# A change to a kernel

A Trainium2 kernel in raw Bass. Each change is traced through the code before it is run; then its result is given, and at the end why.

## The inputs

From the reference program:

~~~python
kernel_name = 'mk_macaron_d1_jaxref_r4_7d5bcb'
_drawn_inputs = setup_inputs
def setup_inputs(seed: int=0):
    np.random.seed(seed)
    _w = jnp.asarray
    def _L0_attn_setup():
        import jax, jax.numpy as jnp
        import numpy as np
        LOCAL_RADIUS = 127
        TOKENS_PER_BLOCK = 16
        NEG = -1000000000.0
        def _concat_3_blocks(x):
            p = jnp.pad(x, [(0, 0), (1, 1), (0, 0), (0, 0), (0, 0)])
            return jnp.concatenate([p[:, :-2], p[:, 1:-1], p[:, 2:]], axis=2)
        def _softmax_with_extra_logit(x, axis=-1):
            m = jnp.maximum(jax.lax.stop_gradient(x.max(axis, keepdims=True)), 0)
            unnorm = jnp.exp(x - m)
            denom = unnorm.sum(axis, keepdims=True) + jnp.exp(-m)
            return unnorm / denom
        key = jax.random.key(seed)
        ks = jax.random.split(key, 5)
        B, L, D, H, dh = (2, 1024, 256, 16, 64)
        return {'x': jax.random.normal(ks[0], (B, L, D), jnp.float32), 'Wq': jax.random.normal(ks[1], (D, H, dh), jnp.float32) * 0.02, 'Wk': jax.random.normal(ks[2], (D, H, dh), jnp.float32) * 0.02, 'Wv': jax.random.normal(ks[3], (D, H, dh), jnp.float32) * 0.02, 'Wo': jax.random.normal(ks[4], (H, dh, D), jnp.float32) * 0.02}
    _L0_attn_in = _L0_attn_setup()
    def _L0_ffn_setup():
        import jax, jax.numpy as jnp
        import numpy as np
        EPS = 1e-08
        def _ternary_linear(x, w):
            alpha = jnp.mean(jnp.abs(w))
            w_t = jnp.sign(w) * (jnp.abs(w) > 0.5 * alpha).astype(w.dtype)
            w_q = w + jax.lax.stop_gradient(w_t - w)
            d = x.shape[-1]
            rms = jnp.sqrt(jnp.sum(x * x, axis=-1, keepdims=True)) / jnp.sqrt(jnp.asarray(d, x.dtype))
            x_norm = x / (rms + EPS)
            return jnp.einsum('bsd,fd->bsf', x_norm, w_q)
        key = jax.random.key(seed)
        k1, k2, k3 = jax.random.split(key, 3)
        d_model, d_ff = (256, 1024)
        B, S = (4, 1024)
        x = jax.random.normal(k1, (B, S, d_model), dtype=jnp.float32)
        w_up = jax.random.normal(k2, (d_ff, d_model), dtype=jnp.float32) * 0.02
        w_down = jax.random.normal(k3, (d_model, d_ff), dtype=jnp.float32) * 0.02
        return {'x': x, 'w_up': w_up, 'w_down': w_down}
    _L0_ffn_in = _L0_ffn_setup()
    _d = {'L0_attn_x': _L0_attn_in['x'], 'L0_attn_Wq': _L0_attn_in['Wq'], 'L0_attn_Wk': _L0_attn_in['Wk'], 'L0_attn_Wv': _L0_attn_in['Wv'], 'L0_attn_Wo': _L0_attn_in['Wo'], 'L0_ffn_w_up': _L0_ffn_in['w_up'], 'L0_ffn_w_down': _L0_ffn_in['w_down']}
    _x0 = _d['L0_attn_x']
    _d['L0_attn_x'] = jax.random.normal(jax.random.fold_in(jax.random.key(seed), 1), (4, 2048, 256), dtype=_x0.dtype)
    del _x0
    return _d
def setup_inputs(seed=0):
    import zlib
    import numpy as np
    out = dict(_drawn_inputs(seed))
    spreads = {}
    factors = {'L0_attn_Wq': 2.959, 'L0_attn_Wk': 3.139}
    for name, (base, spread) in spreads.items():
        noise = np.random.default_rng([zlib.crc32(name.encode()), seed]).standard_normal(out[name].shape)
        drawn = base * np.exp(spread * noise) if base else spread * noise
        out[name] = jnp.asarray(drawn.astype(out[name].dtype))
    for name, factor in factors.items():
        out[name] = (out[name] * factor).astype(out[name].dtype)
    return out
~~~

## The kernel

This version passes the check below. Parts that the changes do not touch are left out, as marked.

~~~python
import concourse.bass as bass
import numpy as np
from concourse import mybir
from contextlib import ExitStack
F32 = mybir.dt.float32
# ... lines 6 to 11 stand in the diff
AX_XY = mybir.AxisListType.XY
RMAX = bass.bass_isa.ReduceOp.max
RADD = bass.bass_isa.ReduceOp.add
P = 128
D = 256
KD = D // P
FF = 1024
NF = FF // P
H, DH = 16, 64
HD = H * DH
NPAIR = H // 2
BATCH, SEQ = 4, 2048
NBLK = BATCH * SEQ // P
BLK_PER_BATCH = SEQ // P
TB = 4
TOK = TB * P
NTILE = NBLK // TB
GROUP = 16
GPB = P // GROUP
LN_EPS = 1e-5
RMS_EPS = 1e-8
# ... lines 33 to 38 stand in the diff
        def sb(name, shape, dt):
            return ctx.enter_context(nc.sbuf_tensor(name, shape, dt))
        self.x = sb("x_resident", [P, FRONT + NBLK + BEHIND, D], F32)
        self.w_up = sb("w_up_ternary_T", [P, KD, FF], F16)
        self.w_down = sb("w_down_ternary_T", [P, NF, D], F16)
# ... lines 44 to 50 stand in the diff
        self.qk_scale = sb("qk_scale", [P, 1], F32)
        self.neg_qk_scale = sb("neg_qk_scale", [P, 1], F32)
        self.vo_scale = sb("vo_scale", [P, 1], F32)
    def block(self, n):
        return self.x[:, FRONT + n, :] if isinstance(n, int) else self.x[:, bass.ds(n + FRONT, 1), :].rearrange("p a d -> p (a d)")
def prepare(nc, w, x_in, wq, wk, wv, wo, w_up, w_down):
    with ExitStack() as ctx:
        def sb(name, shape, dt):
            return ctx.enter_context(nc.sbuf_tensor(name, shape, dt))
        def sem(name):
            return ctx.enter_context(nc.semaphore(name))
# ... lines 62 to 64 left out
        tern_up = sb("tern_up", [P, NF, D], F16)
        tern_down = sb("tern_down", [P, KD, FF], F16)
        positive = sb("positive", [P, NF * D], F16)
# ... lines 68 to 75 left out
        turned = [ctx.enter_context(nc.psum_tensor(f"turned{i}", [P, 4, P], F16)) for i in range(2)]
        up_loaded, down_loaded, raw_loaded = sem("up_loaded"), sem("down_loaded"), [sem(f"raw_{n}_loaded") for n in "qkvo"]
        x_loaded = sem("first_x_loaded")
        pool_step, consts_ready = sem("pool_step"), sem("consts_ready")
# ... lines 80 to 100 left out
        def _(pool):
            for t in (w.ident32, w.ident16, w.mask):
                nc.gpsimd.memset(t[:], 0.0).then_inc(pool_step, 1)
            nc.gpsimd.memset(w.group16[:], 1.0).then_inc(pool_step, 1)
            pool.wait_ge(pool_step, 4)
            for t in (w.ident32, w.ident16):
                nc.gpsimd.affine_select(out=t[:], in_=t[:], compare_op=ALU.not_equal, fill=1.0, base=0,
                                        pattern=[[-1, P]], channel_multiplier=1).then_inc(consts_ready, 1)
            nc.gpsimd.affine_select(out=w.group16[:], in_=w.group16[:], compare_op=ALU.is_ge, fill=0.0,
                                    base=0, pattern=[[-GROUP, GPB]], channel_multiplier=1).then_inc(pool_step, 1)
            pool.wait_ge(pool_step, 5)
# ... lines 112 to 122 stand in the diff
            nc.gpsimd.partition_all_reduce(wmax_all[:], wmax[:], P, RMAX).then_inc(wmax_everywhere, 1)
        @block.vector
        def _(dve):
            steps = [0]
            def step(ins):
                steps[0] += 1
                ins.then_inc(dve_step, 1)
# ... lines 130 to 144 left out
            for n, (src, dst) in enumerate(((raw_up, tern_up), (raw_down, tern_down))):
# ... lines 146 to 148 left out
                nc.vector.scalar_tensor_tensor(out=flat_out, in0=flat_in, scalar=thr[:, n:n + 1], in1=positive[:],
                                               op0=ALU.is_gt, op1=ALU.subtract).then_inc(tern_ready, 1)
# ... lines 151 to 161 left out
            step(nc.vector.scalar_tensor_tensor(out=w.qk_scale[:], in0=pow2[:, 0:1], scalar=DH ** -0.5,
                                                in1=pow2[:, 1:2], op0=ALU.mult, op1=ALU.mult))
            nc.vector.tensor_scalar(w.neg_qk_scale[:], w.qk_scale[:], -1.0, None, ALU.mult)
            nc.vector.tensor_tensor(w.vo_scale[:], pow2[:, 2:3], pow2[:, 3:4], ALU.mult)
            for n, dst in enumerate([*w.wqkv, w.wo]):
                flat = dst[:].rearrange("p s a b -> p s (a b)")
                dve.wait_ge(high_ready, n + 1)
                nc.vector.scalar_tensor_tensor(out=flat[:, LO], in0=raw[n][:], scalar=inv2[:, n:n + 1],
# ... lines 170 to 176 stand in the diff
                    pe.wait_ge(turn_copied, n - 1)
                for j in range(4):
                    m = (4 * n + j) % 16
                    if n < 4:
                        k, f = divmod(m, NF)
                        src = tern_up[:, f, k * P:(k + 1) * P]
                    else:
                        f, k = divmod(m, KD)
                        src = tern_down[:, k, f * P:(f + 1) * P]
                    last = nc.tensor.transpose(turned[n % 2][:, j, :], src, w.ident16[:])
                last.then_inc(turn_done, 1)
        @block.scalar
        def _(act):
            up = w.w_up[:].rearrange("p k f -> p (k f)")
            down = w.w_down[:].rearrange("p f d -> p (f d)")
            for n in range(8):
                act.wait_ge(turn_done, n + 1)
                dst = (up if n < 4 else down)[:, (n % 4) * 512:(n % 4 + 1) * 512]
                nc.scalar.activation(dst, turned[n % 2][:].rearrange("p a b -> p (a b)"),
                                     ACT.Copy).then_inc(turn_copied, 1)
            act.wait_ge(inv2_ready, 1)
            for n, dst in enumerate([*w.wqkv, w.wo]):
                nc.scalar.activation(dst[:, HI].rearrange("p a b -> p (a b)"), raw[n][:], ACT.Copy,
                                     scale=inv2[:, n:n + 1]).then_inc(high_ready, 1)
def ffn_phase(nc, w, x_in=None, out=None):
    first = x_in is not None
    tag = "a" if first else "c"
    with ExitStack() as ctx:
        def sb(name, shape, dt):
            return ctx.enter_context(nc.sbuf_tensor(f"{name}_{tag}", shape, dt))
        def psum(name, shape, dt=F32):
            return ctx.enter_context(nc.psum_tensor(f"{name}_{tag}", shape, dt))
        def sem(name):
            return ctx.enter_context(nc.semaphore(f"{name}_{tag}"))
# ... lines 211 to 219 left out
        xt = [[sb(f"xT{s}{b}", [P, KD, TOK], F16) for b in range(2)] for s in "hl"]
        h = sb("h", [P, NF, TOK], F32)
        hs = [[sb(f"h{s}{b}", [P, NF, TOK], F16) for b in range(2)] for s in "hl"]
# ... lines 223 to 235 left out
        xn2s = [sb(f"x_normed2{s}", [P, TB, D], F16) for s in "hl"]
# ... lines 237 to 245 left out
        turned, xhi_ready, xlo_ready = sem("turned"), sem("xhi_ready"), sem("xlo_ready")
# ... lines 247 to 253 left out
        def separate(eng):
            eng.sem_inc(passed, 1)
        block = ctx.enter_context(nc.Block())
        def tiles(eng, step):
            step(0, 0)
            step(1, 1)
            with eng.Fori(1, NTILE // 2 - 1) as pair:
                step(pair * 2, 0)
                step(pair * 2 + 1, 1)
            for t in range(NTILE - 2, NTILE + (2 if first else 1)):
                step(t, t % 2)
# ... lines 265 to 267 left out
        def _(sp):
            if first:
                src = x_in.rearrange("b (n p) d -> p (b n) d", p=P)
                def load(t, b):
                    if not known(t) or t >= PRELOADED + 2:
                        sp.wait_ge(x_loaded[b], (t - b) * 8 - 16)
                        separate(sp)
# ... lines 275 to 282 left out
            if out is not None:
                dst = out.rearrange("b (n p) d -> p (b n) d", p=P)
                with sp.Fori(0, NTILE) as t:
                    sp.wait_ge(y_added, t * TB + TB)
                    separate(sp)
# ... lines 288 to 291 left out
        def _(pool):
# ... lines 293 to 299 left out
            def h_lo(t, b, c):
# ... lines 301 to 303 left out
                f = slice(2 * c, 2 * c + 2)
                nc.gpsimd.tensor_tensor(hs[LO][b][:, f], h[:, f], hs[HI][b][:, f],
                                        ALU.subtract).then_inc(hlo_ready, 1)
            def step(t, b):
                busy = not known(t) or t < NTILE
                earlier = first and (not known(t) or t >= 2)
                if known(t) and t == 0:
                    if first:
                        pool.sem_inc(xn2lo_ready, 1)
# ... lines 313 to 324 left out
                if earlier:
                    pool.wait_ge(xn2hi_ready, t - 1)
                    pool.wait_ge(g_done, t - 1)
                    nc.gpsimd.tensor_tensor(xn2s[LO][:], xn2[:], xn2s[HI][:], ALU.subtract).then_inc(xn2lo_ready, 1)
# ... lines 329 to 331 left out
            tiles(pool, step)
        @block.vector
        def _(dve):
            count = {"base": 0, "n": 0}
            def step_of(ins):
                count["n"] += 1
                ins.then_inc(dve_step, 1)
                dve.wait_ge(dve_step, count["base"] + count["n"])
            def normalise_begin(t, b):
                if first and (not known(t) or t >= PRELOADED):
                    dve.wait_ge(x_loaded[b], (t - b) * 8)
                    separate(dve)
# ... lines 344 to 346 left out
                separate(dve)
# ... lines 348 to 354 left out
            def normalise_end(t):
# ... lines 356 to 360 left out
                if not known(t) or t >= 1:
                    dve.wait_ge(turned, t * 2)
# ... lines 363 to 365 left out
            def x_lo(t, b):
                for k in range(KD):
                    dve.wait_ge(xhi_ready, t * 2 + k + 1)
                    nc.vector.tensor_tensor(xt[LO][b][:, k], xT_ps[:, k], xt[HI][b][:, k],
# ... lines 370 to 394 left out
            def second_begin(t):
                dve.wait_ge(y_added, t * TB + TB)
                separate(dve)
# ... lines 398 to 400 left out
                separate(dve)
# ... lines 402 to 411 left out
            def g_split(t):
                dve.wait_ge(g_done, t + 2)
                at = (slice(t * TB * GPB, (t + 1) * TB * GPB) if known(t) else bass.ds(t * (TB * GPB), TB * GPB))
                step_of(nc.vector.tensor_copy(w.g[:, :, HI, at], g_ps[:]))
                nc.vector.tensor_tensor(w.g[:, :, LO, at], g_ps[:], w.g[:, :, HI, at],
                                        ALU.subtract).then_inc(g_copied, 1)
            def step(t, b):
# ... lines 419 to 422 left out
                if known(t) and t == 0:
                    if first:
                        dve.sem_inc(g_copied, 1)
# ... lines 426 to 457 left out
            with dve.Fori(1, NTILE // 2 - 1) as pair:
                count["base"], count["n"] = (pair - 1) * per_round + before, 0
# ... lines 460 to 462 left out
            count["base"], count["n"] = before + per_round * (NTILE // 2 - 2), 0
# ... lines 464 to 466 left out
        def _(pe):
            def turn(t):
                for k in range(KD):
# ... lines 470 to 475 left out
                    last.then_inc(turned, 1)
            def up(t, b, pair):
                if pair == 0:
                    pe.wait_ge(xlo_ready, t * 2 + 2)
                for f in (2 * pair, 2 * pair + 1):
# ... lines 481 to 483 left out
                    for k in range(KD):
                        for s in (HI, LO):
# ... lines 486 to 496 left out
            def down(t, b, c):
# ... lines 498 to 500 left out
                for f in range(NF):
                    if c == 0 and f % 2 == 0:
                        pe.wait_ge(hlo_ready, t * 4 + f // 2 + 1)
                    for s in (HI, LO):
# ... lines 505 to 508 left out
            def side(t):
                pe.wait_ge(xn2lo_ready, t + 2)
                pe.wait_ge(g_copied, t + 1)
                for k in range(KD):
                    for c in range(TB):
                        for s in (HI, LO):
                            last = nc.tensor.matmul(g_ps[:, k, c * GPB:(c + 1) * GPB],
                                                    xn2s[s][:, c, k * P:(k + 1) * P], w.group16[:],
                                                    start=(s == HI), stop=(s == LO))
                last.then_inc(g_done, 1)
            def step(t, b):
                if known(t) and t == 0:
                    if first:
                        pe.sem_inc(g_done, 1)
# ... lines 523 to 535 left out
            tiles(pe, step)
        @block.scalar
        def _(act):
            def x_hi(t, b):
                for k in range(KD):
                    act.wait_ge(turned, t * 2 + k + 1)
                    if not known(t) or t >= 2:
                        act.wait_ge(up_done, (t - 1) * NF)
                    nc.scalar.activation(xt[HI][b][:, k], xT_ps[:, k], ACT.Copy).then_inc(xhi_ready, 1)
            def hidden(t, b, pair):
# ... lines 546 to 550 left out
                both = slice(2 * pair, 2 * pair + 2)
# ... lines 552 to 554 left out
                nc.scalar.activation(hs[HI][b][:, both], h[:, both], ACT.Copy).then_inc(hhi_ready, 1)
# ... lines 556 to 558 left out
            def step(t, b):
                if known(t) and t == 0:
                    x_hi(0, 0)
                for pair in range(4):
# ... lines 563 to 566 left out
                    if pair == 1 and first and (not known(t) or t >= 2):
                        act.wait_ge(xn2_ready, (t - 1) * TB)
                        act.wait_ge(g_done, t - 1)
                        nc.scalar.activation(xn2s[HI][:], xn2[:], ACT.Copy).then_inc(xn2hi_ready, 1)
            tiles(act, step)
def attention_phase(nc, w):
    V1, Q0, XTR, Q1, K0, YT1, K1, OUTP, YT0, V0 = PLAIN = range(10)
    SK0, SK1, SV0, SV1 = range(10, 14)
    FIRST_ORDER = [SK1, V1, Q0, XTR, Q1, SV1, K0, YT1, K1, OUTP, YT0, V0]
    LAST_ORDER = [V1, Q0, XTR, Q1, K0, YT1, K1, OUTP, SK0, YT0, V0, SV0]
# ... lines 577 to 581 left out
    LAST_SIDE = {13: SK0, 15: SV0}
    TURNS = (XTR, YT1, YT0)
    KEYS, QUERIES, VALUES = (K0, K1, SK0, SK1), (Q0, Q1), (V0, V1, SV0, SV1)
    SECOND = (K1, Q1, V1, SK1, SV1, YT1)
    N_PIECES = {k: 1 if k in TURNS else 4 if k == OUTP else 2 for k in range(14)}
    NI = len(PLAIN)
    RING = 4
    SIDE = RING
    U = RING * H
# ... lines 591 to 597 stand in the diff
    PRE_ITEMS = len(PRE)
    PRE_KEYS = sum(kind in KEYS for kind in PRE_ORDER)
    with ExitStack() as ctx:
        def sb(name, shape, dt):
            return ctx.enter_context(nc.sbuf_tensor(name, shape, dt))
        def psum(name, shape, dt=F32):
            return ctx.enter_context(nc.psum_tensor(name, shape, dt))
        def sem(name):
            return ctx.enter_context(nc.semaphore(name))
        stats = sb("b_stats", [P, 6], F32)
        mv = sb("b_mean_var", [P, 2], F32)
        var_eps = sb("b_var_eps", [P, 1], F32)
        minus_half = sb("b_minus_half", [P, 1], F32)
        rstd = sb("b_rstd", [P, 1], F32)
        xn = sb("b_x_normed", [P, D], F32)
        xt = [sb(f"b_xT{n}", [P, KD, 2, P], F16) for n in range(2)]
        staged = sb("staged", [P, 2, HD], F16)
# ... lines 615 to 622 stand in the diff
        extra = sb("extra_logit", [P, 2, H], F32)
        denom = sb("denominator", [P, H // 2], F32)
        rden = sb("inv_denominator", [P, H // 2], F32)
        y = [sb(f"y{n}", [P, HD // 2], F32) for n in range(2)]
        yt = sb("yT_parts", [P, 2, NPAIR, P], F16)
        score_ps = [psum(f"score_ps{n}", [P, 4 * P]) for n in range(2)]
        turn_ps = [psum(f"turn_ps{n}", [P, 4 * P]) for n in range(2)]
        y_ps = [psum(f"y_ps{n}", [P, HD // 2]) for n in range(2)]
        item_ps = [psum(f"item_ps{n}", [P, 4 * P]) for n in range(2)]
        class Events:
            def __init__(self, name, ahead=0):
                self.sem, self.ahead = sem(name), ahead
            def wait(self, eng, n):
# ... lines 636 to 646 stand in the diff
        item_done = sem("item_done")
        hi_done = sem("hi_done")
        lo_done = sem("lo_done")
        var_done, rstd_done, xn_done = sem("b_var_done"), sem("b_rstd_done"), sem("b_xn_done")
        k_copied, q_copied = sem("k_copied"), sem("q_copied")
        dve_step, cleared, half_set = sem("b_dve_step"), sem("b_cleared"), sem("half_set")
        y_cleared = sem("y_cleared")
        passed = sem("b_passed")
        block = ctx.enter_context(nc.Block())
        def separate(eng):
            eng.sem_inc(passed, 1)
        class At:
            def __init__(self, b, i):
                self.first, self.last = (isinstance(i, int) and i == 0), (isinstance(i, int) and i == ROUNDS - 1)
                self.round = b * ROUNDS + i
                self.heads = self.round * U
                self.halves = self.round * (2 * RING)
                self.blocks = self.round * RING
                sides = b * 4 + (0 if self.first else 2)
                self.items = self.round * (NI * RING) + (sides + PRE_ITEMS)
                self.his = self.round * ((NI - 1) * RING) + (sides + PRE_ITEMS)
                self.keys = self.round * (2 * RING) + (b * 2 + (PRE_KEYS if self.first else PRE_KEYS + 1))
                self.orders = [PLAIN] * RING
                if self.first:
                    self.orders = [FIRST_ORDER] + [PLAIN] * (RING - 1)
                if self.last:
                    self.orders = [PLAIN] * (RING - 1) + [LAST_ORDER]
# ... lines 674 to 686 left out
            def place(self, j, kind):
# ... lines 688 to 695 left out
        class End(At):
            def __init__(self):
                self.first = self.last = False
                self.heads, self.halves, self.blocks = NBLK * H, NBLK * 2, NBLK
                self.items = PRE_ITEMS + 4 * BATCH + NI * NBLK
                self.his = PRE_ITEMS + 4 * BATCH + (NI - 1) * NBLK
# ... lines 702 to 706 left out
        def side_item(at, j, h):
            if at.first and j == 0:
                return FIRST_SIDE.get(h)
            if at.last and j == RING - 1:
                return LAST_SIDE.get(h)
# ... lines 712 to 715 left out
        def due(at, u):
            j, h = divmod(u, H)
            if u == 0:
                return [] if at.first else [(-1, k) for _, k in finished(at, -1, H - 1)]
            return finished(at, j, h - 1) if h else finished(at, j - 1, H - 1)
        def due_late(at, u):
            return finished(at, RING - 1, H - 1) if at.last and u == U - 1 else []
        def batches(eng, body):
            with eng.Fori(0, BATCH) as b:
                body(At(b, 0), b)
# ... lines 726 to 744 stand in the diff
        def _(sp):
            def copy_keys(slot, c):
                cols = slice(512 * c, 512 * c + 512)
                for parity in range(2):
                    for part in range(2):
                        rows, to = slice(64 * parity, 64 * parity + 64), slice(64 * part, 64 * part + 64)
                        sp.dma_start(kr[to, slot, :, parity, cols], staged[rows, :, cols]).then_inc(k_copied, 16)
            def copy_queries(which, c):
                cols = slice(512 * c, 512 * c + 512)
                for parity in range(2):
                    for part in range(2):
                        rows, to = slice(64 * parity, 64 * parity + 64), slice(64 * part, 64 * part + 64)
                        sp.dma_start(qs[to, which, parity, cols], staged[rows, part, cols]).then_inc(q_copied, 16)
            keys = queries = 0
            for index, (kind, n) in enumerate(PRE):
                if kind in KEYS:
# ... lines 761 to 763 left out
                    copy_keys(SIDE if kind == SK0 else n, int(kind in SECOND))
# ... lines 765 to 771 left out
            def keys_item(at, j, kind, slot, copied):
                sp.wait_ge(lo_done, at.item(j, kind) + 1)
                separate(sp)
                sp.wait_ge(k_copied, copied * DUPS)
                separate(sp)
                copy_keys(slot, int(kind in SECOND))
            def body(at, b):
                for j in range(RING):
                    scores_done.wait(sp, at.heads + H * j - 1)
                    separate(sp)
                    copied = at.keys_before(j)
                    for kind in at.orders[j]:
                        if kind in QUERIES:
                            c = int(kind in SECOND)
                            sp.wait_ge(lo_done, at.item(j, kind) + 1)
                            separate(sp)
                            sp.wait_ge(q_copied, ((at.blocks + j + 1) * 2 + c) * DUPS)
                            separate(sp)
                            copy_queries((j + 1) % 2, c)
                        elif kind in (K0, K1):
                            keys_item(at, j, kind, (j + 2) % RING, copied)
                            copied = copied + 1
                        elif kind in (SK0, SK1):
                            if kind == SK0:
                                scores_done.wait(sp, at.heads + H * j + H // 2 - 1)
                                separate(sp)
                            keys_item(at, j, kind, SIDE, copied)
# ... lines 799 to 803 left out
        def _(pool):
            nc.gpsimd.memset(minus_half[:], -0.5).then_inc(half_set, 1)
            pool.wait_ge(half_set, 1)
            def inverse_deviation(n):
                pool.wait_ge(var_done, n + 1)
                nc.gpsimd.tensor_tensor(rstd[:], var_eps[:], minus_half[:], ALU.pow).then_inc(rstd_done, 1)
            def body(at, b):
                for u in range(U):
                    j, h = divmod(u, H)
# ... lines 813 to 829 stand in the diff
                for k in tiles:
                    for m, (a, b) in enumerate(((HI, HI), (HI, LO), (LO, HI))):
                        last = nc.tensor.matmul(out, left(k, a), right(k, b), start=(k == 0 and m == 0),
                                                stop=(k == n - 1 and m == 2))
                return last
            def bank_free(index, gap):
                pe.wait_ge(lo_done, index - (gap - 1))
            def project(kind, bank, source, pieces=(0, 1)):
                c = int(kind in SECOND)
                if kind not in VALUES:
                    wt = w.wqkv[1 if kind in KEYS else 0]
                    for r in range(4):
                        if r // 2 in pieces:
                            cols = slice((4 * c + r) * P, (4 * c + r + 1) * P)
                            last = parts(bank[:, r * P:(r + 1) * P], lambda k, s: wt[:, s, k, cols], source, range(KD), KD)
                else:
                    cols = slice(512 * c, 512 * c + 512)
                    last = parts(bank[:], source, lambda k, s: w.wqkv[2][:, s, k, cols], pieces, KD)
# ... lines 848 to 854 left out
            def turn_y(h, e):
                bank = y_ps[h]
                y_done.wait(pe, e)
# ... lines 858 to 870 left out
            def scores(at, u):
                j, h = divmod(u, H)
                pair, parity = divmod(h, 2)
                max_done.wait(pe, at.heads + u - 2)
                if h == 0:
                    pe.wait_ge(k_copied, at.keys_before(j) * DUPS)
                    pe.wait_ge(q_copied, (at.blocks + j + 1) * 2 * DUPS)
                if h == H // 2 and at.first and j == 0:
                    pe.wait_ge(k_copied, (at.keys_before(j) + 1) * DUPS)
# ... lines 880 to 889 stand in the diff
                        last = nc.tensor.matmul(out[:, t * P:(t + n) * P], q, kr[:, slot:slot + n, part, parity, cols],
                                                start=not started, stop=(not todo and part == LO),
                                                skip_group_check=True)
                        started = True
# ... lines 894 to 900 stand in the diff
            def values(at, v):
                j, h = divmod(v, H)
                if h == 0:
                    pe.wait_ge(lo_done, at.item(j, V1) + 1)
                if h == H // 2:
# ... lines 906 to 915 stand in the diff
                return lambda k, s: w.g[:, k, s, bass.ts(b, P)]
            def block_item(at, b, j, kind, pieces):
                index = at.item(j, kind)
                bank, gap = at.place(j, kind)
                if kind == XTR:
                    y_done.wait(pe, at.halves + 2 * j - 1)
                    turn_x(bank, at.blocks + j + 2)
# ... lines 923 to 934 left out
                elif kind in (SK0, SV0):
# ... lines 936 to 942 left out
            for index, (kind, n) in enumerate(PRE):
# ... lines 944 to 950 left out
                project(kind, pre_bank(index), side_source(0) if kind in (SK0, SV0) else block_source(n))
            def body(at, b):
                for u in range(U):
                    j, h = divmod(u, H)
                    turn_probs(at, u - TURN_LAG)
# ... lines 956 to 960 left out
                        if kind not in TURNS:
                            block_item(at, b, j, kind, (piece,))
                    if h == XTR_SLOT:
                        block_item(at, b, j, XTR, (0,))
                    if side in (SK0, SV0, SV1):
                        block_item(at, b, j, side, (0, 1))
                    values(at, u - PV_LAG)
# ... lines 968 to 974 stand in the diff
            pe.sem_inc(scores_done.sem, 1)
            batches(pe, body)
            end = End()
            turn_probs(end, -2)
            values(end, -3)
            turn_probs(end, -1)
            values(end, -2)
            values(end, -1)
            turn_y(1, end.halves - 1)
            pe.wait_ge(lo_done, end.items)
            project_out(item_ps[0], end.items)
        def destination(kind, part, xt_parity, slot):
# ... lines 987 to 991 left out
            if kind in VALUES:
                return vr[:, slot, part, 512 * c:512 * c + 512]
# ... lines 994 to 998 left out
        def ring_slot(j, kind):
            return SIDE if kind in (SK0, SK1, SV0, SV1) else (j + (1 if kind == V1 else 2)) % RING
        @block.scalar
        def _(act):
            def high(kind, index, bank, xt_parity, slot, waits=()):
                act.wait_ge(item_done, index + 1)
                for s, n in waits:
                    act.wait_ge(s, n)
                dst, src = destination(kind, HI, xt_parity, slot), result(kind, bank)
                nc.scalar.activation(dst, src, ACT.Copy).then_inc(hi_done, 1)
# ... lines 1009 to 1021 stand in the diff
                    return
                copied = at.keys_before(j) if j >= 0 else 0
                starts = at.first and j == 0
                waits = []
                if kind == Q0:
                    waits = [(k_copied, (copied if starts else copied - 1) * DUPS)]
                if kind == SK1:
# ... lines 1029 to 1031 left out
                if kind in (K0, K1):
                    waits = [(q_copied, ((at.blocks + j + 1) * 2 + 1 + (kind == K1)) * DUPS)]
                if kind == SK0:
                    waits = [(k_copied, (copied + 1) * DUPS)]
                if kind == V0:
                    waits = [(pv_done.sem, at.heads + H * j + pv_done.ahead)]
                if kind == SV0:
                    waits = [(pv_done.sem, at.heads + (H * j + H // 2) + pv_done.ahead)]
# ... lines 1040 to 1066 stand in the diff
        def _(dve):
            count = {"base": 0, "n": 0}
            def step(ins):
                count["n"] += 1
                ins.then_inc(dve_step, 1)
                dve.wait_ge(dve_step, count["base"] + count["n"])
            def low(kind, hi_index, bank, xt_parity, slot):
                dve.wait_ge(hi_done, hi_index + 1)
                dst, hi = (destination(kind, part, xt_parity, slot) for part in (LO, HI))
                src = result(kind, bank)
# ... lines 1077 to 1083 stand in the diff
                dve.wait_ge(item_done, index + 1)
                nc.vector.scalar_tensor_tensor(out=w.block(n), in0=bank[:, 0:D], scalar=w.vo_scale[:],
                                               in1=w.block(n), op0=ALU.mult, op1=ALU.add).then_inc(lo_done, 1)
            def statistics(n):
                step(nc.vector.bn_stats(stats[:], w.block(n)))
                separate(dve)
                step(nc.vector.bn_aggr(mv[:], stats[:]))
                nc.vector.tensor_scalar(var_eps[:], mv[:, 1:2], LN_EPS, None, ALU.add).then_inc(var_done, 1)
# ... lines 1092 to 1097 left out
            def normalise_y(at, v, items_before):
                j, h = divmod(v, H)
                eight = slice(h - 7, h + 1)
                extra_done.wait(dve, at.halves + 2 * j + half(v))
                step(nc.vector.tensor_tensor(denom[:], sums[:, j % 2, eight], extra[:, j % 2, eight], ALU.add))
                step(nc.vector.reciprocal(rden[:], denom[:]))
                pv_done.wait(dve, at.heads + v)
                dve.wait_ge(item_done, items_before)
                nc.vector.tensor_tensor(y[half(v)][:].rearrange("p (h e) -> p h e", h=8),
                                        y_ps[half(v)][:].rearrange("p (h e) -> p h e", h=8),
                                        rden[:].unsqueeze(2).broadcast_to([P, 8, DH]),
# ... lines 1109 to 1112 left out
            for index, (kind, n) in enumerate(PRE):
                low(kind, index, pre_bank(index), n % 2, SIDE if kind == SV0 else n)
# ... lines 1115 to 1117 left out
            def item(at, j, kind):
                if kind == OUTP:
                    add_out(at.item(j, kind), at.blocks + j - 1, at.place(j, kind)[0])
                else:
                    low(kind, at.hi(j, kind), at.place(j, kind)[0], j % 2, ring_slot(j, kind))
            before = count["n"]
            PER_ROUND = RING * (2 + 2 * 2)
            def body(at, b):
# ... lines 1126 to 1141 stand in the diff
                    if h == NORM_SLOT:
                        normalise_x(at.blocks + j + 3, at.item(j, XTR) + 1)
                    if h in (3, 11):
                        normalise_y(at, u - 4, at.before(j))
# ... lines 1146 to 1152 stand in the diff
            batches(dve, body)
            end = End()
            count["base"], count["n"] = before + PER_ROUND * BATCH * ROUNDS, 0
            turned_low(end, -2)
            turned_low(end, -1)
            normalise_y(end, -1, end.items)
            low(YT1, end.his, y_ps[1], 0, 0)
            add_out(end.items + 1, NBLK - 1, item_ps[0])
# ... lines 1161 to 1183 left out
~~~

## The check

Each version is built for the chip and then run in the instruction-level simulator with its race detector on. The run must end, and the outputs must be finite and agree with the reference within bounds. A version can fail by a data race, a semaphore race, a deadlock, NaN or inf, wrong values, a read of memory that it has not written, or a refusal by the build. The simulator fills memory that was never written with NaN and refuses most reads of bytes that still belong to an earlier tile.

## Change 1, to the kernel above

~~~diff
--- before.py
+++ after.py
@@ -6,6 +6,7 @@
 F16 = mybir.dt.float16
 BF16 = mybir.dt.bfloat16
 I32 = mybir.dt.int32
+U16 = mybir.dt.uint16
 ALU = mybir.AluOpType
 ACT = mybir.ActivationFunctionType
 AX_X = mybir.AxisListType.X
@@ -33,6 +34,7 @@
 NEG = -1.0e30
 FRONT, BEHIND = 1, 3
 HI, LO = 0, 1
+INNER, FIRST, LAST = 0, 1, 2
 PRELOADED = 2
 class Persistent:
     def __init__(self, nc, ctx):
@@ -44,7 +46,7 @@
         self.wqkv = [sb(f"w{n}_split", [P, 2, KD, HD], F16) for n in "qkv"]
         self.wo = sb("wo_split", [P, 2, NPAIR, D], F16)
         self.g = sb("side_sums_T", [P, KD, 2, (BATCH + 1) * P], F16)
-        self.mask = sb("mask", [P, 4 * P], BF16)
+        self.mask = sb("mask", [P, 3, 3 * P], BF16)
         self.ident32 = sb("ident32", [P, P], F32)
         self.ident16 = sb("ident16", [P, P], F16)
         self.group16 = sb("group_one_hot", [P, GPB], F16)
@@ -112,11 +114,10 @@
             nc.gpsimd.affine_select(out=w.group16[:], in_=w.group16[:], compare_op=ALU.is_ge, fill=0.0,
                                     base=GROUP - 1, pattern=[[GROUP, GPB]],
                                     channel_multiplier=-1).then_inc(consts_ready, 1)
-            left, right = w.mask[:, 0:P], w.mask[:, 3 * P:4 * P]
-            nc.gpsimd.affine_select(out=left, in_=left, compare_op=ALU.is_gt, fill=NEG,
-                                    base=0, pattern=[[1, P]], channel_multiplier=-1).then_inc(consts_ready, 1)
-            nc.gpsimd.affine_select(out=right, in_=right, compare_op=ALU.is_gt, fill=NEG,
-                                    base=0, pattern=[[-1, P]], channel_multiplier=1).then_inc(consts_ready, 1)
+            for place, compare, sign in ((INNER, ALU.not_equal, 1), (FIRST, ALU.is_gt, 1), (LAST, ALU.is_gt, -1)):
+                outer = w.mask[:, place, 0:P]
+                nc.gpsimd.affine_select(out=outer, in_=outer, compare_op=compare, fill=NEG, base=0,
+                                        pattern=[[-sign, P]], channel_multiplier=sign).then_inc(consts_ready, 1)
             pool.wait_ge(absum_ready, 2)
             nc.gpsimd.partition_all_reduce(absum_all[:], absum[:], P, RADD).then_inc(absum_everywhere, 1)
             pool.wait_ge(wmax_ready, 4)
@@ -170,7 +171,7 @@
                                                in1=flat[:, HI], op0=ALU.mult, op1=ALU.subtract)
         @block.tensor
         def _(pe):
-            pe.wait_ge(consts_ready, 5)
+            pe.wait_ge(consts_ready, 6)
             for n in range(8):
                 pe.wait_ge(tern_ready, 1 + n // 4)
                 if n >= 2:
@@ -591,7 +592,7 @@
     ROUNDS = BLK_PER_BATCH // RING
     DUPS = 4 * 16
     STATS_SLOT, NORM_SLOT = 12, 13
-    TURN_LAG, PV_LAG = 2, 3
+    EXP_LAG, TURN_LAG, PV_LAG = 1, 2, 3
     PRE = [(XTR, 0), (K0, 0), (K1, 0), (XTR, 1), (V0, 0), (V1, 0), (K0, 1), (K1, 1), (V0, 1), (Q0, 0), (Q1, 0),
            (SV0, 0), (SK0, 0)]
     PRE_ORDER = [kind for kind, _ in PRE]
@@ -615,8 +616,8 @@
         qs = sb("q_stacked", [P, 2, 2, HD], F16)
         kr = sb("k_twice", [P, RING + 1, 2, 2, HD], F16)
         vr = sb("v_parts", [P, RING + 1, 2, HD], F16)
-        probs = [sb(f"probs{n}", [P, 4 * P], F32) for n in range(2)]
-        pt = [sb(f"probsT{n}", [P, 2, 4 * P], F16) for n in range(2)]
+        probs = [sb(f"probs{n}", [P, 3 * P], F32) for n in range(2)]
+        pt = [sb(f"probsT{n}", [P, 2, 5 * P], F16) for n in range(2)]
         score_max = sb("score_max", [P, 2, H], F32)
         bias = sb("exp_bias", [P, 2, H], F32)
         sums = sb("prob_sums", [P, 2, H], F32)
@@ -636,11 +637,13 @@
                 eng.wait_ge(self.sem, n + 1 + self.ahead)
         scores_done = Events("scores_done", 1)
         max_done = Events("max_done", 2)
-        bias_done = Events("bias_done")
+        bias_done = Events("bias_done", 1)
         exp_done = Events("exp_done", 2)
         turned = Events("b_turned", TURN_LAG)
         pthi_done = Events("pthi_done", TURN_LAG)
         ptlo_done = Events("ptlo_done", TURN_LAG + 2)
+        merged = Events("merged")
+        parted = Events("parted", TURN_LAG + 1)
         pv_done = Events("pv_done", PV_LAG + 2)
         extra_done = Events("extra_done", 1)
         y_done = Events("y_done", 2)
@@ -726,19 +729,27 @@
                 with eng.Fori(1, ROUNDS - 1) as i:
                     body(At(b, i), b)
                 body(At(b, ROUNDS - 1), b)
-        LEFT, MIDDLE, OWN, RIGHT = range(4)
-        def tiles(at, v):
+        OUTER, MIDDLE, OWN, LEFT, RIGHT = range(5)
+        BEYOND = 3
+        merged_cols = slice(0, 3 * P)
+        def place_of(at, v):
             j = v // H
             if at.first and j == 0:
-                return range(MIDDLE, RIGHT + 1)
+                return FIRST
             if (at.last and j == RING - 1) or (at.first and j < 0) or isinstance(at, End):
-                return range(LEFT, OWN + 1)
-            return range(LEFT, RIGHT + 1)
-        def columns(at, v):
-            t = tiles(at, v)
-            return slice(t[0] * P, (t[-1] + 1) * P)
-        def slot_of_tile(j, t):
-            return {LEFT: (j - 1) % RING, MIDDLE: SIDE, OWN: j % RING, RIGHT: (j + 1) % RING}[t]
+                return LAST
+            return INNER
+        def score_tiles(at, v):
+            j, place = v // H, place_of(at, v)
+            left, right = (j - 1) % RING, (j + 1) % RING
+            tiles = [(OUTER, right if place == FIRST else left), (MIDDLE, SIDE), (OWN, j % RING)]
+            return tiles + ([(BEYOND, right)] if place == INNER else [])
+        def value_tiles(at, v):
+            j, place = v // H, place_of(at, v)
+            left, right = (j - 1) % RING, (j + 1) % RING
+            inner = [(MIDDLE, SIDE), (OWN, j % RING)]
+            return inner + ([(LEFT, left), (RIGHT, right)] if place == INNER
+                            else [(OUTER, right if place == FIRST else left)])
         def half(v):
             return (v % H) // (H // 2)
         @block.sync
@@ -813,17 +824,35 @@
                     max_done.wait(pool, at.heads + u)
                     nc.gpsimd.tensor_tensor(bias[:, j % 2, h:h + 1], score_max[:, j % 2, h:h + 1],
                                             w.neg_qk_scale[:], ALU.mult).then_inc(bias_done.sem, 1)
+                    part_outer(at, u - TURN_LAG)
                     if h == STATS_SLOT:
                         inverse_deviation(at.blocks + j + 3)
+            def part_outer(at, v):
+                ptlo_done.wait(pool, at.heads + v)
+                pv_done.wait(pool, at.heads + v - 2)
+                if place_of(at, v) != INNER:
+                    pool.sem_inc(parted.sem, 1)
+                    return
+                separate(pool)
+                for t, sign in ((LEFT, 1), (RIGHT, -1)):
+                    last = nc.gpsimd.affine_select(out=pt[v % 2][:, :, t * P:(t + 1) * P], in_=pt[v % 2][:, :, 0:P],
+                                                   compare_op=ALU.is_gt, fill=0.0, base=0,
+                                                   pattern=[[0, 2], [-sign, P]], channel_multiplier=sign)
+                last.then_inc(parted.sem, 1)
+            pool.sem_inc(parted.sem, 1)
+            pool.sem_inc(bias_done.sem, 1)
             inverse_deviation(0)
             nc.gpsimd.memset(vr[:, 2:], 0.0).then_inc(cleared, 1)
             inverse_deviation(1)
             for t in (*probs, *pt, yt):
                 nc.gpsimd.memset(t[:], 0.0).then_inc(cleared, 1)
             nc.gpsimd.memset(sums[:], 1.0).then_inc(cleared, 1)
+            nc.gpsimd.memset(bias[:], 0.0).then_inc(cleared, 1)
             nc.gpsimd.memset(extra[:], 1.0).then_inc(cleared, 1)
             inverse_deviation(2)
             batches(pool, body)
+            part_outer(End(), -2)
+            part_outer(End(), -1)
         @block.tensor
         def _(pe):
             def parts(out, left, right, tiles, n):
@@ -880,10 +909,10 @@
                 out = score_ps[u % 2]
                 cols = slice(pair * P, (pair + 1) * P)
                 q = qs[:, j % 2, parity, cols]
-                todo, started = list(tiles(at, u)), False
+                todo, started = score_tiles(at, u), False
                 while todo:
-                    t, slot, n = todo[0], slot_of_tile(j, todo[0]), 1
-                    while n < len(todo) and slot_of_tile(j, todo[n]) == slot + n:
+                    (t, slot), n = todo[0], 1
+                    while n < len(todo) and todo[n][1] == slot + n:
                         n += 1
                     todo = todo[n:]
                     for part in (HI, LO):
@@ -894,7 +923,7 @@
                 last.then_inc(scores_done.sem, 1)
             def turn_probs(at, v):
                 exp_done.wait(pe, at.heads + v)
-                for t in tiles(at, v):
+                for t in (OUTER, MIDDLE, OWN):
                     last = nc.tensor.transpose(turn_ps[v % 2][:, t * P:(t + 1) * P],
                                                probs[v % 2][:, t * P:(t + 1) * P], w.ident32[:])
                 last.then_inc(turned.sem, 1)
@@ -906,10 +935,12 @@
                     pe.wait_ge(lo_done, at.item(j, YT1) + 1)
                 ptlo_done.wait(pe, at.heads + v)
                 out = y_ps[half(v)][:, (h % 8) * DH:(h % 8 + 1) * DH]
-                passes = [(t, a, b) for t in tiles(at, v) for a, b in ((HI, HI), (HI, LO), (LO, HI))]
-                for n, (t, a, b) in enumerate(passes):
+                passes = [(t, slot, a, b) for t, slot in value_tiles(at, v) for a, b in ((HI, HI), (HI, LO), (LO, HI))]
+                for n, (t, slot, a, b) in enumerate(passes):
+                    if n == 6:
+                        parted.wait(pe, at.heads + v)
                     last = nc.tensor.matmul(out, pt[v % 2][:, a, t * P:(t + 1) * P],
-                                            vr[:, slot_of_tile(j, t), b, h * DH:(h + 1) * DH],
+                                            vr[:, slot, b, h * DH:(h + 1) * DH],
                                             start=(n == 0), stop=(n == len(passes) - 1))
                 last.then_inc(pv_done.sem, 1)
             def side_source(b):
@@ -968,7 +999,7 @@
                     for kind, piece in PIECES[h]:
                         if kind in (YT0, YT1):
                             block_item(at, b, j, kind, (piece,))
-            pe.wait_ge(cleared, 8)
+            pe.wait_ge(cleared, 9)
             pe.wait_ge(y_cleared, 1)
             pe.wait_ge(lo_done, PRE_ITEMS)
             pe.sem_inc(pv_done.sem, 2)
@@ -1009,13 +1040,12 @@
             def turned_high(at, v):
                 turned.wait(act, at.heads + v)
                 pv_done.wait(act, at.heads + v - 2)
-                cols = columns(at, v)
-                nc.scalar.activation(pt[v % 2][:, HI, cols], turn_ps[v % 2][:, cols], ACT.Copy).then_inc(pthi_done.sem, 1)
+                nc.scalar.activation(pt[v % 2][:, HI, merged_cols], turn_ps[v % 2][:, merged_cols], ACT.Copy).then_inc(pthi_done.sem, 1)
             for index, (kind, n) in enumerate(PRE):
                 waits = {(K0, 1): [(k_copied, DUPS)], (K1, 1): [(k_copied, 2 * DUPS)],
                          (Q0, 0): [(k_copied, 3 * DUPS)], (Q1, 0): [(k_copied, 4 * DUPS)],
                          (SK0, 0): [(q_copied, DUPS)],
-                         (SV0, 0): [(cleared, 8)]}.get((kind, n), [])
+                         (SV0, 0): [(cleared, 9)]}.get((kind, n), [])
                 high(kind, index, pre_bank(index), n % 2, SIDE if kind == SV0 else n, waits)
             def item(at, j, kind):
                 if kind == OUTP:
@@ -1040,27 +1070,29 @@
                 if kind == SV1:
                     waits = [(pv_done.sem, at.heads + pv_done.ahead)]
                 high(kind, at.item(j, kind), at.place(j, kind)[0], j % 2, ring_slot(j, kind), waits)
+            def exponentials(at, v):
+                j, h = divmod(v, H)
+                bias_done.wait(act, at.heads + v)
+                head = probs[v % 2][:]
+                nc.scalar.activation(head, head, ACT.Exp, bias=bias[:, j % 2, h:h + 1],
+                                     scale=w.qk_scale[:], accum_out=sums[:, j % 2, h:h + 1]).then_inc(exp_done.sem, 1)
+                if h % 8 == 7:
+                    eight = slice(h - 7, h + 1)
+                    nc.scalar.activation(extra[:, j % 2, eight], bias[:, j % 2, eight],
+                                         ACT.Exp).then_inc(extra_done.sem, 1)
             def body(at, b):
                 for u in range(U):
-                    j, h = divmod(u, H)
                     turned_high(at, u - TURN_LAG)
+                    exponentials(at, u - EXP_LAG)
                     for n, kind in due(at, u):
                         item(at, n, kind)
-                    bias_done.wait(act, at.heads + u)
-                    head = probs[u % 2][:, columns(at, u)]
-                    nc.scalar.activation(head, head, ACT.Exp, bias=bias[:, j % 2, h:h + 1],
-                                         scale=w.qk_scale[:], accum_out=sums[:, j % 2, h:h + 1]).then_inc(exp_done.sem, 1)
-                    if h % 8 == 7:
-                        eight = slice(h - 7, h + 1)
-                        nc.scalar.activation(extra[:, j % 2, eight], bias[:, j % 2, eight],
-                                             ACT.Exp).then_inc(extra_done.sem, 1)
                     for n, kind in due_late(at, u):
                         item(at, n, kind)
-            act.sem_inc(exp_done.sem, exp_done.ahead)
-            act.sem_inc(extra_done.sem, extra_done.ahead)
+            act.sem_inc(exp_done.sem, 1)
             batches(act, body)
             end = End()
             turned_high(end, -2)
+            exponentials(end, -1)
             turned_high(end, -1)
             high(YT1, end.items, y_ps[1], 0, 0)
         @block.vector
@@ -1077,7 +1109,7 @@
                 nc.vector.tensor_tensor(dst, src, hi, ALU.subtract).then_inc(lo_done, 1)
             def turned_low(at, v):
                 pthi_done.wait(dve, at.heads + v)
-                cols = columns(at, v)
+                cols = merged_cols
                 nc.vector.tensor_tensor(pt[v % 2][:, LO, cols], turn_ps[v % 2][:, cols], pt[v % 2][:, HI, cols],
                                         ALU.subtract).then_inc(ptlo_done.sem, 1)
             def add_out(index, n, bank):
@@ -1126,16 +1158,25 @@
                 count["base"], count["n"] = at.round * PER_ROUND + before, 0
                 for u in range(U):
                     j, h = divmod(u, H)
+                    late = list(due(at, u))
+                    turned.wait(dve, at.heads + u - 2)
                     scores_done.wait(dve, at.heads + u)
-                    turned.wait(dve, at.heads + u - 2)
+                    place = place_of(at, u)
+                    if place == INNER:
+                        separate(dve)
+                        nc.vector.copy_predicated(score_ps[u % 2][:, 0:P], w.mask[:, LAST, 0:P].bitcast(U16),
+                                                  score_ps[u % 2][:, BEYOND * P:(BEYOND + 1) * P]
+                                                  ).then_inc(merged.sem, 1)
+                    else:
+                        dve.sem_inc(merged.sem, 1)
+                    turned_low(at, u - TURN_LAG)
+                    merged.wait(dve, at.heads + u)
                     separate(dve)
-                    cols = columns(at, u)
-                    nc.vector.tensor_tensor_reduce(out=probs[u % 2][:, cols], in0=score_ps[u % 2][:, cols],
-                                                   in1=w.mask[:, cols],
+                    nc.vector.tensor_tensor_reduce(out=probs[u % 2][:], in0=score_ps[u % 2][:, merged_cols],
+                                                   in1=w.mask[:, place, :],
                                                    scale=1.0, scalar=0.0, op0=ALU.add, op1=ALU.max,
                                                    accum_out=score_max[:, j % 2, h:h + 1]).then_inc(max_done.sem, 1)
-                    turned_low(at, u - TURN_LAG)
-                    for n, kind in due(at, u):
+                    for n, kind in late:
                         item(at, n, kind)
                     if h == STATS_SLOT:
                         statistics(at.blocks + j + 3)
@@ -1146,7 +1187,7 @@
                     for n, kind in due_late(at, u):
                         item(at, n, kind)
                 assert count["n"] == PER_ROUND
-            dve.wait_ge(cleared, 8)
+            dve.wait_ge(cleared, 9)
             dve.sem_inc(max_done.sem, max_done.ahead)
             dve.sem_inc(ptlo_done.sem, 2)
             dve.sem_inc(y_done.sem, 1)
~~~

### Trace

1. Hunks in order.
 - U16 and the INNER/FIRST/LAST indices are added.
 - `w.mask` goes from [P,4P] to [P,3,3P], with three `affine_select` calls. The `consts_ready` wait goes from 5 to 6.
 - `EXP_LAG` is added. `probs` shrinks to 3P and `pt` grows to 5P.
 - `bias_done` gets ahead=1. `merged` and `parted` (ahead 3) are new.
 - Tile helpers are split into score tiles and value tiles.
 - Pool gains `part_outer` and a `bias` memset (`cleared` 9).
 - PE scores, turns and values use the new tiles, with a wait on `parted` at pass 6.
 - ACT runs exponentials one head late.
 - DVE gains `copy_predicated` and runs `turned_low` before the max.

2. Mask values. INNER uses `not_equal` on p-i, so only the diagonal is NEG. FIRST keeps p-i>0, the right-neighbour rule. LAST has sign -1 and keeps i-p>0, the left-neighbour rule. Columns P..3P stay 0 from the memset. Increments of `consts_ready`: 2 identities + 1 group + 3 masks = 6, which matches the wait.

3. Is the merge right? The predicate is `w.mask[:, LAST, 0:P].bitcast(U16)`, nonzero where i<=p. There column i takes BEYOND (right), and elsewhere the left score stays. The right tile is legal for i<p and the left for i>p. The diagonal, illegal for both, takes the right score and then NEG. Each legal key appears once, so max and sum are unchanged. Operands: one PSUM tensor input, an SBUF mask and a 4-byte PSUM output, which agrees with the Trainium skill's PSUM page on one PSUM input and 4-byte writes. The skill does not say whether a 16-bit predicate may go with fp32 data.

4. Score tiles. INNER j=0: (0,3),(1,4),(2,0),(3,1) gives runs of two, 3-4 and 0-1. Output columns 0:2P and 2P:4P fit one 2 KiB bank. j=3: slots 2,4,3,0, all single. FIRST: 1,4,0. LAST: 2,4,3. Positions t are consecutive, so `t:t+n` matches the slots. Only the first matmul has start, and later columns find cleared bits.

5. Transposed split. `pt` has key on the partition and query on the column. LEFT keeps p-q>0 (key > query) and RIGHT keeps q-p>0. Pattern [[0,2],[-sign,P]] covers both HI and LO. Destinations 3P:4P and 4P:5P fit 5P. INNER has 12 passes: 0-5 are MIDDLE and OWN, 6 starts LEFT, so the wait at `n == 6` covers both split tiles. In FIRST and LAST, pass 6 is OUTER, already ordered by `ptlo_done`.

6. Hazards on `pt`. `part_outer` reads 0:3P bytes after `ptlo_done.wait(v)`, which follows `pthi_done`. It overwrites LEFT/RIGHT after `pv_done.wait(v - 2)`. The next writer of OUTER is `turned_high(v+2)`, which waits pv_done of v; that in turn followed the parted wait. These are closed in both directions. `copy_predicated` comes after `scores_done`, `merged.wait` precedes the reduce, and PE rewrites the bank only after max_done(u-2).

7. Counts. `parted` starts at 1; v=-2 makes 2 and v=-1 makes 3, so a wait for v needs v+4. values(-3) needs 1: met. `bias_done` has one early increment, and exponentials(-1) needs 1. `exp_done`: one early plus exponentials(-1) makes 2; turn_probs(-2) needs 1 and turn_probs(-1) needs 2. `extra_done`: v=-1 has h=15, so it supplies the one formerly given by `sem_inc`, and normalise_y at u=3 needs 1. `cleared`: vr 1, probs 2, pt 2, yt 1, sums 1, bias 1, extra 1 = 9.

8. First reads. exponentials(-1) reads probs[1] (zeros) and bias[:,1,15] (zero), cleared before the ACT wait of 9 at SV0. It gives exp(0)=1 and extra 1, finite. values(-3) uses slots 2, 4 and 3, covered by `vr[:, 2:]`. turn_probs always reads 3P, all written.

9. Places. at.first with j=-1 is LAST. A middle round with j=-1 is INNER, which is block 3 or a later inner block. at.last with j=-1 is block 11, INNER. End is LAST with left 2 and own 3. Parities of j=-1 and -1%2 match block 63's.

10. Deadlock? In slot u DVE needs pthi(u-2), so ACT must have left its items of slot u-1. Those items come from PE slot u-1 or earlier, before scores(u). ACT then needs turned(u-2), at the head of PE slot u, and pv(u-4), in PE slot u-1. PE values(u-3) needs parted(u-3), from Pool slot u-1, which needs max(u-1) and ptlo(u-3). ACT's exp(u-1) needs bias(u-1). V0 waits for pv of the previous block's last head, PE slot 2 of the block. No edge points forward. At the end, PE's turn(-2), values(-3), turn(-1), values(-2), values(-1) pair with Pool's two final calls and with exponentials(end,-1). Lines 956-960 (which place scores) are left out.

11. Is a `parted` wait met by the wrong increment? At block 14's last head v=w the place is INNER and `last.then_inc(parted.sem, 1)` comes from the datapath. One slot later v=w+1 is LAST and `pool.sem_inc(parted.sem, 1)` comes from the sequencer. Its waits are ptlo(w+1) and pv(w-1), plus max_done(w+3) earlier. None printed follows parted(w). The PSUM page says a sequencer-only increment may fire while earlier engine work is in flight, so by the code alone PE's wait for w could be met by that `sem_inc`. In time, the split of w is issued a whole head earlier, and a bias multiply is queued behind it. Both increments come from one engine in program order. A detector that orders increments per engine stays silent; one that follows the skill page would report it. This stays open.

12. The same mix on `merged` is closed, since DVE waits for `merged` in each slot. FIRST to INNER puts the sequencer increment first, which is harmless.

13. Space: mask +1280 B, pt +1024 B, probs -1024 B. Net growth is 1280 B per partition; the total cannot be formed. Two semaphores are added.

14. ACT's late extra reads eight bias columns, each covered by the last bias wait. Rewriting bias for the same j%2 comes two blocks later, behind max events that follow the exp chain.

15. Weighing. Arithmetic, counts, first trips and drains all agree. The riskiest new access is PE's read of LEFT/RIGHT in `pt`, closed by `parted.wait(pe, at.heads + v)`, except for step 11's single transition per batch, where the margin is one head of time. The forecast is a pass, with a semaphore race on `parted` as the main alternative and the predicate's dtype behind it.

Verdict before the run: it passes the check (chance of passing: 66 in 100).

### Result

The version failed with a semaphore race.

~~~text
SemaphoreRace: Pool (I-5167) increments semaphore 158:parted from 243 to 244 and is not ordered after PE (I-12559)'s wait for it >= 243, which can be met by Pool (I-5160) (incremented it to 243) and also by this update: on hardware the wait may pass after either.
~~~

## Trying a fix

Step 11 found this fault. PE's wait for 243 is `parted.wait(pe, at.heads + v)` with v = 239; I-5160 is that head's second `affine_select`, and I-5167 is head 240's `pool.sem_inc(parted.sem, 1)`, raising 243 to 244. Pool must first wait for the preceding head's increment.

~~~diff
--- before.py
+++ after.py
@@ -832,4 +832,5 @@
                 pv_done.wait(pool, at.heads + v - 2)
                 if place_of(at, v) != INNER:
+                    parted.wait(pool, at.heads + v - 1)
                     pool.sem_inc(parted.sem, 1)
                     return
~~~

Pool now waits for 243 before raising 244, so the sequencer's increment follows the datapath increment that PE counted. At v = -2 the wait asks for 1, which the early `sem_inc` supplies, and later waits ask only for Pool's preceding increment, so no deadlock arises. No count or space total changes. The remaining risk is a hidden race or the predicate's dtype; `merged` is already waited for in every DVE slot. Chance of passing: 77 in 100.

The patched version passed the check.

The pass confirms the order between the two increments; the patched version was not run on a chip. The patch cures the fault. Only the switch from an INNER head to a LAST one needs the wait, once per batch; at the other FIRST and LAST heads the preceding increment is itself a `sem_inc` of Pool's sequencer, so no order was missing there. The try's "must" is too strict: a `sem_inc` ordered after PE's own wait for 243 would also be safe. It gives up letting Pool's sequencer run past the preceding split. The printed code shows no other place to mend.

## Why change 1 failed

The PSUM page of the Trainium skill says that a sequencer-only instruction waits for earlier ones to be dispatched, not completed, so it can pass a running split. Before the change PE's reads of `pt` waited on `ptlo_done` alone, raised after its early `sem_inc` only by compute instructions of DVE. A chip could be harmed: PE could read LEFT and RIGHT of `pt` before they are complete, though no run shows how often the timing allows it.

The trace in hindsight. Step 11 found the exact pair, then left it open on the split being "issued a whole head earlier" and on both increments coming "from one engine in program order". Issue time is not completion, and the rule it had just cited says so. The printed code already held the contrast: on DVE, `merged.wait(dve, at.heads + u)` stands in every slot before the next `dve.sem_inc(merged.sem, 1)`. Step 15 then ranked a known unordered increment below a pass.

Step 6 called `pt` closed because pv_done "followed the parted wait". It does follow that wait, but for the last INNER head of a batch the wait could pass early, so pv_done did not show that the split was over. Step 6 also misstates what `part_outer` reads: `in_=pt[v % 2][:, :, 0:P]` takes only the OUTER columns of both parts, not 0:3P; this does not change the fault. The counts recount correctly: 6 for `consts_ready`, 9 for `cleared`, v + 4 for `parted`, net 1280 B. The predicate dtype that step 3 doubted is unchanged in the patched version, which passed.

To carry over. When one semaphore is raised by a compute instruction on one branch and by a bare `sem_inc` on the other, check at each switch from the first to the second that a wait or an explicit drain orders the bare `sem_inc` after the earlier increment, or that a wait orders it after the wait that counts it; program order on one engine does not supply that order.
